# A change to a kernel

A Trainium2 kernel in raw Bass. Each change is traced through the code before it is run; then its result is given, and at the end why.

## The inputs

From the reference program:

~~~python
kernel_name = 'mk_flamingo_gated_d4_seqx_r4_c07a69'
~~~

The reference program's inputs, by name, type and shape:

~~~text
x: float32 [32, 112, 256]
ctx_1024: float32 [32, 375, 256]
mask_BxS2_bk0: bool [32, 375]
mask_BxSxS2_fk0: float32 [32, 112, 375]
mask_BxS2_bf1: bool [32, 375]
mask_BxSxS2_ik1: int32 [32, 112, 375]
g_xattn: float32 [4]
g_ffn: float32 [4]
L0_xattn_Wq: float32 [256, 256]
L0_xattn_bq: float32 [256]
L0_xattn_Wk: float32 [256, 256]
L0_xattn_bk: float32 [256]
L0_xattn_Wo: float32 [256, 256]
L0_xattn_bo: float32 [256]
L0_ffn_Wr: float32 [256, 8]
L0_ffn_norm_w: float32 [8, 256]
L0_ffn_Wg: float32 [8, 256, 512]
L0_ffn_Wu: float32 [8, 256, 512]
L0_ffn_Wd: float32 [8, 512, 256]
L0_ffn_f_norm: float32 [256]
L0_ffn_fWg: float32 [256, 128]
L0_ffn_fWu: float32 [256, 128]
L0_ffn_fWd: float32 [128, 256]
L1_ffn_ew: float32 [6, 3]
L1_ffn_act_w: float32 [6]
L1_ffn_We: float32 [20, 256, 256]
L1_ffn_be: float32 [20, 256]
L1_ffn_Wq: float32 [6, 256, 256]
L1_ffn_Wk: float32 [6, 256, 256]
L1_ffn_Wv: float32 [6, 256, 256]
L1_ffn_Wo: float32 [6, 256, 256]
L1_ffn_ln_g: float32 [256]
L1_ffn_ln_b: float32 [256]
L2_xattn_Wq: float32 [256, 256]
L2_xattn_bq: float32 [256]
L2_xattn_Wk: float32 [256, 256]
L2_xattn_bk: float32 [256]
L2_xattn_Wv: float32 [256, 256]
L2_xattn_bv: float32 [256]
L2_xattn_Wo: float32 [256, 256]
L2_xattn_bo: float32 [256]
L2_ffn_ternary_weight: int32 [256, 256]
L2_ffn_bias: float32 [256]
L2_ffn_act_scale: float32 []
L3_xattn_gamma: float32 [256]
L3_xattn_beta: float32 [256]
L3_ffn_router_w: float32 [8, 256]
L3_ffn_router_b: float32 [8]
L3_ffn_expert_weights: float32 [8, 256, 256]
~~~

## The kernel

This version passes the check below. Parts that the changes do not touch are left out, as marked.

~~~python
import concourse.bass as bass
from concourse import mybir
from itertools import count as counter
F32 = mybir.dt.float32
U32 = mybir.dt.uint32
I32 = mybir.dt.int32
U8 = mybir.dt.uint8
ALU = mybir.AluOpType
ACT = mybir.ActivationFunctionType
AX = mybir.AxisListType
B, S, D, L = 32, 112, 256, 375
P = 128
DC = D // P
# ... lines 14 to 23 left out
def sem(nc, name):
    return nc.alloc_semaphore(f"{name}_{next(SERIAL)}")
# ... lines 26 to 79 left out
def opening_constants(k, w, o, s, pool):
# ... lines 81 to 84 left out
    pool.memset(k.half[:, :], 0.5)
# ... lines 86 to 153 left out
def first_attention(k, m, t):
    nc = k.nc
    CT, XR, AHEAD, LAG = 4, 4, 10, 3
    with nc.cleanup_on_exit():
# ... lines 158 to 166 left out
        w.ctx_t_loaded = [sem(nc, f"ctx_t{j}_loaded") for j in range(CT)]
# ... lines 168 to 186 left out
        LOGITS, PLACES = (k.ps[0:S, ATT, 256 + i * G * E:256 + (i + 1) * G * E] for i in range(2))
# ... lines 188 to 192 left out
        ctx_loaded = [sem(nc, f"ctx{j}_loaded") for j in range(NB)]
# ... lines 194 to 199 left out
        with nc.Block() as block:
            @block.sync
            def _(sp):
                opening_loads(k, w, o, sp)
                sp.wait_ge(o.s["zeros_ready"], 1)
                for j in range(CT, B):
# ... lines 206 to 212 left out
                    if 2 * CT < j <= 2 * CT + E:
# ... lines 214 to 216 left out
                    if j == 2 * NB + E:
# ... lines 218 to 224 left out
            def _(pool):
# ... lines 226 to 250 left out
                def scatter(j):
                    g, turn = divmod(j - 20, G)
# ... lines 253 to 261 left out
                for j in range(B):
# ... lines 263 to 266 left out
                    if j == 4:
                        pool.iota(m.iota_i[:, :], pattern=[[1, E]], base=0, channel_multiplier=0).then_inc(m.s["iota_ready"], 1)
                        pool.iota(m.base_i[:, :], pattern=[[CAPACITY, E]], base=0, channel_multiplier=0).then_inc(m.s["iota_ready"], 1)
# ... lines 270 to 272 left out
                    n, turn = divmod(j - 8, HB)
# ... lines 274 to 289 left out
            def _(dve):
# ... lines 291 to 309 left out
                def mask_scores(j):
                    u, v = j % 2, j % LAG
                    dve.wait_ge(s["scores_done"], j + 1)
                    dve.wait_ge(s["masks_done"], j + 1)
                    if j >= LAG:
                        dve.wait_ge(s["probs_transposed"], j - LAG + 1)
                    dve.tensor_tensor_reduce(out=probs[:, v, :], in0=k.ps[0:S, SCORE + u, 0:L], in1=add[:, u, :], scale=1.0, scalar=BIG,
                                             op0=ALU.add, op1=ALU.min, accum_out=neg_top[:, v:v + 1]).then_inc(s["logits_done"], 1)
# ... lines 318 to 336 left out
                for j in range(B + LAG + 1):
# ... lines 338 to 352 left out
                    if j < B:
                        mask_scores(j)
# ... lines 355 to 369 left out
                    g, turn = divmod(j - 22, G)
# ... lines 371 to 384 left out
            def _(act):
# ... lines 386 to 418 left out
                def copy_xt(b):
                    act.wait_ge(t.s["transposed"], b + 1)
                    act.wait_ge(s["xn_transposed"], min(b + TOKENS + 3, B))
                    n, i = divmod(b, HB)
# ... lines 423 to 455 left out
            def _(pe):
# ... lines 457 to 484 left out
                def transpose_probs(j):
                    u = j % 2
                    pe.wait_ge(s["probs_done"], j + 1)
                    if j:
                        pe.wait_ge(s["probs_t_copied"], j)
                    for r in range(KC):
                        mm = pe.transpose(k.ps[0:KR, PT, r * S:(r + 1) * S], probs[:, j % LAG, r * KR:(r + 1) * KR], k.ident[0:S, 0:S])
                    mm.then_inc(s["probs_transposed"], 1)
# ... lines 493 to 500 left out
                def token_logits(b):
                    g, i = divmod(b, G)
                    n, at = divmod(b, HB)
# ... lines 504 to 509 left out
                    for c in range(DC):
                        mm = pe.matmul(LOGITS[:, i * E:(i + 1) * E], t.xr_t[n][:, c, at * S:(at + 1) * S], m.wr[:, c, :], start=c == 0, stop=c == DC - 1)
                    mm.then_inc(t.s["logits_done"], 1)
                def attend(j):
                    u = j % 2
                    if j < NB:
                        pe.wait_ge(k.ctx_first[j], 16)
                    else:
                        pe.wait_ge(ctx_loaded[j % NB], 16 * (j // NB))
                    pe.wait_ge(s["probs_t_copied"], j + 1)
                    if j:
                        pe.wait_ge(s["att_copied"], j)
                    for a in range(DC):
                        for r in range(KC):
                            mm = pe.matmul(k.ps[:, ATT, a * S:(a + 1) * S], k.ctx_sb[0:KR, j % NB, r, a * P:(a + 1) * P], probs_t[:, u, r, :],
                                           start=r == 0, stop=r == KC - 1)
                    mm.then_inc(s["att_done"], 1)
# ... lines 527 to 540 left out
                for j in range(B + LAG):
# ... lines 542 to 562 left out
                    if 0 <= j - 2 < B:
                        attend(j - 2)
# ... lines 565 to 611 left out
def routed_pieces(j):
    first = j * S
    out = []
    while first < (j + 1) * S:
        t, p = divmod(first, P)
# ... lines 617 to 623 left out
def routed_storage(k, r):
# ... lines 625 to 631 left out
    r.tiles_loaded = [sem(nc, f"tiles{h}_loaded") for h in range(B // NB)]
# ... lines 633 to 655 left out
def masked_storage(k, e):
# ... lines 657 to 661 left out
    e.ctx_t_loaded = [sem(nc, f"ctx_t{j}_loaded") for j in range(MASKED_CT)]
    e.mask_loaded = [sem(nc, f"mask{j}_loaded") for j in range(MASKED_MR)]
# ... lines 664 to 685 left out
def masked_attention(k, r, e):
# ... lines 687 to 691 left out
    with nc.cleanup_on_exit():
# ... lines 693 to 714 left out
        ctx_loaded = [sem(nc, f"ctx{j}_loaded") for j in range(NB)]
        with nc.Block() as block:
# ... lines 717 to 763 left out
            def _(dve):
# ... lines 765 to 770 left out
                def mask_scores(j):
                    u, v = j % 2, j % LAG
                    dve.wait_ge(s["scores_done"], j + 1)
                    dve.wait_ge(s["add_done"], j + 1)
                    if j >= 2:
                        dve.wait_ge(s["logits_done"], j - 1)
                    dve.scalar_tensor_tensor(kept[:, u, :], add[:, u, :], 0.0, k.ps[0:S, SCORE + u, 0:L], ALU.is_equal, ALU.mult).then_inc(s["kept_done"], 1)
                    dve.wait_ge(s["kept_done"], j + 1)
                    if j >= LAG:
                        dve.wait_ge(s["probs_transposed"], j - LAG + 1)
                    dve.tensor_tensor_reduce(out=probs[:, v, :], in0=kept[:, u, :], in1=add[:, u, :], scale=1.0, scalar=BIG,
                                             op0=ALU.add, op1=ALU.min, accum_out=neg_top[:, v:v + 1]).then_inc(s["logits_done"], 1)
# ... lines 783 to 809 left out
                for j in range(B + LAG + 1):
                    if j < B:
                        mask_scores(j)
# ... lines 813 to 887 left out
            def _(pe):
# ... lines 889 to 905 left out
                def transpose_probs(j):
                    u = j % 2
                    pe.wait_ge(s["probs_done"], j + 1)
                    if j >= 2:
                        pe.wait_ge(s["probs_t_copied"], j - 1)
                    for r in range(KC):
                        mm = pe.transpose(k.ps[0:KR, PT + u, r * S:(r + 1) * S], probs[:, j % LAG, r * KR:(r + 1) * KR], k.ident[0:S, 0:S])
                    mm.then_inc(s["probs_transposed"], 1)
                def attend(j):
                    u = j % 2
                    if j >= NB:
                        pe.wait_ge(ctx_loaded[j % NB], 16 * (j // NB))
                    pe.wait_ge(s["probs_t_copied"], j + 1)
                    if j >= 2:
                        pe.wait_ge(s["o_centred"], j - 1)
                    for r in range(KC):
                        mm = pe.matmul(k.ps[0:S, OUT + u, 0:D], probs_t[:, u, r, :], k.ctx_sb[0:KR, j % NB, r, :], start=r == 0, stop=r == KC - 1)
                    mm.then_inc(s["att_done"], 1)
                transpose_xn(0)
                for j in range(B + LAG):
# ... lines 926 to 936 left out
                    if 0 <= j - 2 < B:
                        attend(j - 2)
# ... lines 939 to 945 left out
NODES, HEADS, HD = 6, 8, D // 8
EDGES = 20
PAIR = 2
PS = PAIR * S
# ... lines 950 to 952 left out
def searched_edges():
    first = 0
    out = []
    for c in range(NODES):
        sources = min(c + 1, 5)
        start = c - sources
        out.append(((first + sources - 1, c), (first, start + 1), (first + sources // 2, start + sources // 2 + 1)))
        first += sources
    return out
def searched_storage(k, net):
    nc = k.nc
    net.wq, net.wqh, net.wkh, net.wv, net.wo = (sb(nc, name, [P, NODES, DC, D], F32) for name in ("wq", "wqh", "wkh", "wv", "wo"))
    net.bqh, net.bkh, net.bv, net.bo = (sb(nc, name, [P, NODES, DC], F32) for name in ("bqh", "bkh", "bv", "bo"))
    net.gamma = sb(nc, "gamma", [S, D], F32)
    net.beta = sb(nc, "beta", [S, D], F32)
    net.ew = sb(nc, "ew", [P, NODES * 3], F32)
    net.act_w = sb(nc, "act_w", [P, NODES], F32)
    net.be = sb(nc, "be", [P, EDGES, DC], F32)
    net.be_s = sb(nc, "be_s", [P, NODES, 3, DC], F32)
# ... lines 972 to 975 left out
    net.raw_loaded = [sem(nc, f"raw{c}_loaded") for c in range(NODES)]
    edges = searched_edges()
    def load_raw(sp, n):
        c, i = divmod(n, 5)
# ... lines 980 to 983 left out
E, F, F4, TOP_K, CAPACITY = 8, 512, 128, 2, 1024
# ... lines 985 to 987 left out
HB = G // GH
HS = HB * S
ROWS = E * CAPACITY
TILES = 4
UR = TILES * P
# ... lines 993 to 998 stand in the diff
    w.fwu = sb(nc, "fwu", [P, DC, F4], F32)
    w.fwd = sb(nc, "fwd", [P, D], F32)
    w.f_norm = sb(nc, "f_norm", [P, DC], F32)
    w.wr = sb(nc, "wr", [P, DC, E], F32)
    w.norm = sb(nc, "norm", [P, E, DC], F32)
    w.iota_i = sb(nc, "iota_i", [S, E], I32)
    w.base_i = sb(nc, "base_i", [S, E], I32)
    w.iota = sb(nc, "iota", [S, E], F32)
    w.base = sb(nc, "base", [S, E], F32)
    w.counts = sb(nc, "counts", [S, E], F32)
# ... lines 1009 to 1011 left out
    w.rstd = sb(nc, "rstd", [S, B], F32)
    w.r_inv = sb(nc, "r_inv", [S, B], F32)
    w.xr_scale = sb(nc, "xr_scale", [S, B], F32)
    w.fetch_at = sb(nc, "fetch_at", [S, TOP_K, B], U32)
    w.coef = sb(nc, "coef", [S, TOP_K, B], F32)
# ... lines 1017 to 1022 stand in the diff
def expert_slot(k, w):
    w.wg.append(sb(k.nc, "wg", [P, DC, F], F32))
    w.wu.append(sb(k.nc, "wu", [P, DC, F], F32))
    w.wd.append(sb(k.nc, "wd", [P, FC, D], F32))
def token_half_scales(k, w, pool, n):
# ... lines 1028 to 1032 left out
def token_sizes(k, w, pool, g):
    cut = slice(g * G, (g + 1) * G)
    pool.wait_ge(w.s["vars_scaled"], GH * (g + 1))
    pool.tensor_tensor(w.r_inv[:, cut], w.var_eps[:, cut], k.half[0:S, 0:G], ALU.pow).then_inc(w.s["sizes_done"], 1)
# ... lines 1037 to 1045 left out
def routing_storage(k, w, net):
# ... lines 1047 to 1049 left out
    t.xr = [home[0:S].rearrange("p n c d -> p (n c) d")[:, 0:G, :] for home in homes]
    spare = net.wo[:, :, :, :].rearrange("p n c d -> p (n c d)")
    rests = [home[:, :, :, :].rearrange("p n c d -> p (n c d)")[:, G * D:G * D + DC * HS] for home in homes]
# ... lines 1053 to 1065 left out
    t.logits = piece(G, E)
    t.top = piece(G)
    t.exps = piece(G, E)
    t.total = piece(G)
    t.probs = piece(G, E)
# ... lines 1071 to 1073 left out
    t.route = piece(TOP_K, G, E)
    t.routes = piece(G, E)
    t.group_count = piece(E)
    t.place = piece(G, E)
    t.late = piece(G, E)
    t.picked = piece(2, TOP_K, G, E)
# ... lines 1080 to 1087 left out
    assert taken[0] <= NODES * DC * D
# ... lines 1089 to 1099 left out
def token_norm(k, w, t, dve, x):
    g, j = divmod(x, G)
    dve.wait_ge(w.s["xr_scales_done"], x // HB + 1)
    dve.tensor_scalar(t.xr[g][:, j, :], k.x_sb[:, x, :], w.mean_var[:, x, 0:1], w.xr_scale[:, x:x + 1], ALU.subtract, ALU.mult).then_inc(t.s["normed"], 1)
def token_shift(k, w, t, dve, g, at):
# ... lines 1105 to 1107 left out
    dve.tensor_tensor(t.logits, at.rearrange("p (g e) -> p g e", g=G), each(w.r_inv[:, cut], E), ALU.mult).then_inc(t.s["logits_taken"], 1)
    dve.wait_ge(t.s["logits_taken"], g + 1)
    linked(t, dve, dve.tensor_reduce(t.top, t.logits, AX.X, ALU.max))
    dve.tensor_tensor(t.logits, t.logits, each(t.top, E), ALU.subtract).then_inc(t.s["logits_read"], 1)
# ... lines 1112 to 1114 left out
def token_pick(k, w, t, dve, g):
# ... lines 1116 to 1118 left out
    linked(t, dve, dve.tensor_tensor(t.probs, t.exps, each(t.total, E), ALU.mult))
# ... lines 1120 to 1126 left out
    for r in range(TOP_K):
        ins = dve.tensor_tensor(t.route[:, r, :, :], w.iota[:, :].unsqueeze(1).broadcast_to([S, G, E]), each(t.best_f[:, :, r], E), ALU.is_equal)
# ... lines 1129 to 1132 left out
def token_places(k, w, t, pe, g, at):
# ... lines 1134 to 1137 left out
    pe.matmul(at.rearrange("p (g e) -> p g e", g=G), k.ones[0:S, 0:S], w.counts[:, :].unsqueeze(1).broadcast_to([S, G, E]), start=False, stop=False)
    for j in range(G - 1):
        mm = pe.matmul(at[:, (j + 1) * E:G * E].rearrange("p (g e) -> p g e", e=E), k.ones[0:S, 0:S],
                       t.routes[:, j, :].unsqueeze(1).broadcast_to([S, G - 1 - j, E]), start=False, stop=j == G - 2)
    mm.then_inc(t.s["places_done"], 1)
def token_rows(k, w, t, dve, g, at):
# ... lines 1144 to 1146 left out
    ins = dve.scalar_tensor_tensor(t.place, place_ps, float(CAPACITY - 1), w.base[:, :].unsqueeze(1).broadcast_to([S, G, E]), ALU.min, ALU.add)
# ... lines 1148 to 1156 left out
def token_scatter(k, t, pool, g, n):
    j, r = divmod(n, TOP_K)
# ... lines 1159 to 1177 left out
def token_self(k, t, dve, x):
    g, j = divmod(x, G)
    at = k.x_sb[:, x, :]
    dve.scalar_tensor_tensor(at, t.xr[g][:, j, :], t.self_gain[:, j:j + 1], at, ALU.mult, ALU.add).then_inc(t.s["self_added"], 1)
def shared_storage(k, q, pad, free):
# ... lines 1183 to 1188 left out
    q.LOGITS = k.ps[0:S, q.LOGITS_BANK, 0:G * E]
    names = "last_transposed last_copied gate_done gated_done up_done hidden_done down_done added"
    q.s = {n: sem(nc, n) for n in names.split()}
LAST = B // G - 1
# ... lines 1193 to 1205 left out
def shared_vectors(k, w, t, q, dve, PLACES):
    s = q.s
    def hide(n):
        g, h = divmod(n, GH)
# ... lines 1210 to 1213 left out
        if g >= 2:
            dve.wait_ge(s["down_done"], HB // 2 * (n - 3))
        dve.tensor_tensor(q.hidden[:, g % 2, h, :], q.gated[:, h, :], k.ps[:, q.UP, 0:HS], ALU.mult).then_inc(s["hidden_done"], 1)
    def add_shared(n):
        g, h = divmod(n, GH)
        for j in range(h * HB, (h + 1) * HB):
            x = k.x_sb[:, g * G + j, :]
            pair, u = divmod(g * G + j, 2)
            if u == 0:
                dve.wait_ge(s["down_done"], pair + 1)
# ... lines 1224 to 1255 left out
def shared_scalars(k, t, q, act):
    s = q.s
    def copy(n):
        h, c = divmod(n, DC)
# ... lines 1260 to 1275 left out
def shared_products(k, w, t, q, pe, PLACES):
    s = q.s
    xr_t = t.xr_t + [q.last_t[:, h, :, :] for h in range(GH)]
    def transpose(n):
        h, c = divmod(n, DC)
# ... lines 1281 to 1291 left out
    def route_rows(h):
# ... lines 1293 to 1295 left out
        for i in range(HB):
            j = h * HB + i
            for c in range(DC):
                mm = pe.matmul(q.LOGITS[:, j * E:(j + 1) * E], q.last_t[:, h, c, i * S:(i + 1) * S], w.wr[:, c, :], start=c == 0, stop=c == DC - 1)
# ... lines 1300 to 1307 left out
        for bank, weights, read, done in ((q.GATE, w.fwg, "gated_done", "gate_done"), (q.UP, w.fwu, "hidden_done", "up_done")):
# ... lines 1309 to 1313 left out
    def down(n):
        g, h = divmod(n, GH)
# ... lines 1316 to 1318 left out
        for p in range(HB // 2):
# ... lines 1320 to 1325 left out
            mm.then_inc(s["down_done"], 1)
# ... lines 1327 to 1347 left out
def run_experts(k, w, net):
    nc = k.nc
    UNITS_E = CAPACITY // UR
    N = E * UNITS_E
    with nc.cleanup_on_exit():
# ... lines 1353 to 1357 left out
        rows_in = [sem(nc, f"rows{u}_in") for u in range(N)]
        rows_out = [sem(nc, f"rows{u}_out") for u in range(N)]
        names = "transposed rows_copied gate_done gated_done up_done hidden_done down_done out_copied"
        s = {n: sem(nc, n) for n in names.split()}
        RT, GATE, UP, DOWN = 0, 2, 4, 6
        with nc.Block() as block:
            @block.sync
            def _(sp):
                for u in range(N + 2):
                    if u < N:
# ... lines 1368 to 1370 left out
                    if u == 1:
                        for e in range(1, EXPERT_RING):
                            load_expert(k, w, sp, e)
                    if u >= 2:
                        sp.wait_ge(s["out_copied"], 2 * (u - 1))
                        sp.dma_start(k.outputs[(u - 2) * UR:(u - 1) * UR, :].rearrange("(p t) d -> p t d", p=P), out[:, u % 2, :, :]).then_inc(rows_out[u - 2], 16)
                    e, last = divmod(u - 1 - UNITS_E, UNITS_E)
# ... lines 1378 to 1383 stand in the diff
                for u in range(N):
                    sp.wait_ge(rows_out[u], 16)
            @block.gpsimd
            def _(pool):
                for t, name in ((net.ew[:, :], "L1_ffn_ew"), (net.act_w[:, :], "L1_ffn_act_w")):
# ... lines 1389 to 1393 left out
                for c, edges in enumerate(searched_edges()):
# ... lines 1395 to 1399 left out
                for c in range(NODES):
# ... lines 1401 to 1403 left out
                pool.wait_ge(net.s["ends_scaled"], 2 * NODES)
                pool.wait_ge(net.s["rows_scaled"], 2)
                pool.wait_ge(net.s["be_scaled"], 3 * NODES)
            @block.scalar
            def _(act):
                def copy_rows(u):
                    if u == 0:
                        act.wait_ge(w.s["norms_loaded"], 16 * E)
# ... lines 1412 to 1414 left out
                    for c in range(DC):
                        ins = act.activation(rows_t[:, u % 2, c, :], k.ps[:, RT + c, :], ACT.Copy, scale=w.norm[:, u // UNITS_E, c:c + 1])
                    ins.then_inc(s["rows_copied"], 1)
                copy_rows(0)
                for n in range(N * FC):
# ... lines 1420 to 1423 left out
                    if n % FC == 2 and n // FC + 1 < N:
                        copy_rows(n // FC + 1)
            @block.vector
            def _(dve):
                def copy_out(u):
                    if u >= 2:
                        dve.wait_ge(rows_out[u - 2], 16)
                    for b in range(2):
                        dve.wait_ge(s["down_done"], 2 * u + b + 1)
                        dve.tensor_copy(out[:, u % 2, 2 * b:2 * b + 2, :], k.ps[:, DOWN + b, :].rearrange("p (t d) -> p t d", t=2)).then_inc(s["out_copied"], 1)
                for n in range(N * FC):
                    u, f = divmod(n, FC)
                    dve.wait_ge(s["gated_done"], n + 1)
                    dve.wait_ge(s["up_done"], n + 1)
                    if u >= 2 and f == 0:
                        dve.wait_ge(s["down_done"], 2 * (u - 1))
# ... lines 1440 to 1442 left out
                copy_out(N - 1)
            @block.tensor
            def _(pe):
# ... lines 1446 to 1453 left out
                def down(u):
                    for t in range(TILES):
                        if t % 2 == 0 and u:
                            pe.wait_ge(s["out_copied"], 2 * (u - 1) + t // 2 + 1)
                        for f in range(FC):
                            if t == 0:
                                pe.wait_ge(s["hidden_done"], u * FC + f + 1)
                            mm = pe.matmul(k.ps[:, DOWN + t // 2, t % 2 * D:(t % 2 + 1) * D], hidden[:, u % 2, f, t * P:(t + 1) * P],
                                           w.wd[u // UNITS_E % EXPERT_RING][:, f, :], start=f == 0, stop=f == FC - 1)
                        if t % 2:
                            mm.then_inc(s["down_done"], 1)
                transpose(0)
                for n in range(N * FC):
                    u, f = divmod(n, FC)
                    e = u // UNITS_E
# ... lines 1469 to 1473 left out
                    for c in range(DC):
                        mm = pe.matmul(k.ps[:, GATE + n % 2, :], w.wg[e % EXPERT_RING][:, c, f * P:(f + 1) * P], rows_t[:, u % 2, c, :], start=c == 0, stop=c == DC - 1)
# ... lines 1476 to 1478 left out
                    for c in range(DC):
                        mm = pe.matmul(k.ps[:, UP + n % 2, :], w.wu[e % EXPERT_RING][:, c, f * P:(f + 1) * P], rows_t[:, u % 2, c, :], start=c == 0, stop=c == DC - 1)
# ... lines 1481 to 1483 left out
                    if f == 1 and u + 1 < N:
                        transpose(u + 1)
                down(N - 1)
def gathered_attention(k, w, net):
    nc = k.nc
    SCALE = D ** -0.5
# ... lines 1490 to 1496 stand in the diff
    with nc.cleanup_on_exit():
        mask_in = sb(nc, "mask_in", [S, MR, 2, L], F32)
        ctx_t = sb(nc, "ctx_t", [P, CT, DC, L], F32)
        fetched = sb(nc, "fetched", [S, FR, TOP_K, D], F32)
        minus_one = sb(nc, "minus_one", [S, 1], F32)
# ... lines 1502 to 1516 left out
        edge_t = sb(nc, "edge_t", [P, EDGE_RING, DC, D], F32)
        XNT, SCORE, PT, OUT, PRODUCT, BIAS = 0, 1, 3, 4, 6, 7
        OUT_BIAS = PRODUCTS * DC
        def product_bank(q):
            return OUT if q < FIRST and q % 2 else PRODUCT
# ... lines 1522 to 1525 left out
        fetch_loaded = [sem(nc, f"fetch{j}_loaded") for j in range(FR)]
        edge_loaded = [sem(nc, f"edge{j}_loaded") for j in range(EDGE_RING)]
        ctx_loaded = [sem(nc, f"ctx{j}_loaded") for j in range(NB)]
        ctx_t_loaded = [sem(nc, f"ctx_t{j}_loaded") for j in range(CT)]
        mask_loaded = [sem(nc, f"mask{j}_loaded") for j in range(MR)]
        with nc.Block() as block:
            @block.sync
            def _(sp):
# ... lines 1534 to 1537 left out
                def load_ctx_t(j):
                    if j >= CT:
                        sp.wait_ge(s["scores_done"], j - CT + 1)
                    sp.dma_start(ctx_t[:, j % CT, :, :], k.ctx_t_dram[j]).then_inc(ctx_t_loaded[j % CT], 16)
                def load_ctx(j):
                    sp.wait_ge(s["att_done"], j - NB + 1)
# ... lines 1544 to 1554 stand in the diff
                    if j % 2 == 0:
                        load_masks(j // 2)
                    load_ctx_t(j)
                    if j >= NB:
                        load_ctx(j)
                for j in range(NB):
# ... lines 1561 to 1586 left out
            def _(dve):
# ... lines 1588 to 1605 left out
                def mask_scores(j):
                    u, v = j % 2, j % LAG
                    dve.wait_ge(s["scores_done"], j + 1)
                    dve.wait_ge(s["keep_done"], j + 1)
                    if j >= 2:
                        dve.wait_ge(s["logits_done"], j - 1)
                    dve.scalar_tensor_tensor(kept[:, u, :], k.ps[0:S, SCORE + u, 0:L], -1.0, keep[:, u, :], ALU.add, ALU.mult).then_inc(s["kept_done"], 1)
                    dve.wait_ge(s["kept_done"], j + 1)
                    dve.wait_ge(s["add_done"], j + 1)
                    if j >= LAG:
                        dve.wait_ge(s["probs_transposed"], j - LAG + 1)
                    dve.tensor_tensor_reduce(out=probs[:, v, :], in0=kept[:, u, :], in1=add[:, u, :], scale=1.0, scalar=BIG,
                                             op0=ALU.add, op1=ALU.min, accum_out=neg_top[:, v:v + 1]).then_inc(s["logits_done"], 1)
# ... lines 1619 to 1634 left out
                def copy_biases():
                    dve.wait_ge(s["products_done"], PRODUCTS)
# ... lines 1637 to 1639 left out
                def add_out_biases():
                    dve.wait_ge(s["out_biases_done"], 1)
                    dve.tensor_tensor(net.bo[:, :, :], k.ps[:, BIAS, OUT_BIAS:OUT_BIAS + NODES * DC].rearrange("p (c a) -> p c a", a=DC), net.be_s[:, :, 0, :],
# ... lines 1643 to 1652 left out
                for j in range(B + LAG + 1):
                    if j < B:
                        mask_scores(j)
# ... lines 1656 to 1671 left out
            def _(act):
# ... lines 1673 to 1703 left out
                def copy_product(q):
                    c, i = divmod(q, 3)
                    act.wait_ge(s["products_done"], q + 1)
                    act.activation((net.wqh, net.wkh, net.wv)[i][:, c, :, :], k.ps[:, product_bank(q), :].rearrange("p (a d) -> p a d", a=DC), ACT.Copy,
# ... lines 1708 to 1711 left out
                for q in range(FIRST):
                    copy_product(q)
                copy_xn(0)
                for j in range(B + LAG):
# ... lines 1716 to 1724 left out
                    if j < HALVES and j % DC == DC - 1:
                        copy_product(j // DC + FIRST)
                act.wait_ge(s["products_copied"], PRODUCTS)
            @block.tensor
            def _(pe):
# ... lines 1730 to 1745 left out
                def transpose_probs(j):
                    pe.wait_ge(s["probs_done"], j + 1)
                    if j >= 1:
                        pe.wait_ge(s["probs_t_copied"], j)
                    for r in range(KC):
                        mm = pe.transpose(k.ps[0:KR, PT, r * S:(r + 1) * S], probs[:, j % LAG, r * KR:(r + 1) * KR], k.ident[0:S, 0:S])
                    mm.then_inc(s["probs_transposed"], 1)
                def attend(j):
                    u = j % 2
                    if j >= NB:
                        pe.wait_ge(ctx_loaded[j % NB], 16 * (j // NB))
                    pe.wait_ge(s["probs_t_copied"], j + 1)
                    if j == 0:
                        pe.wait_ge(s["products_copied"], FIRST)
                    if j >= 2:
                        pe.wait_ge(s["residual_done"], j - 1)
                    for r in range(KC):
                        mm = pe.matmul(k.ps[0:S, OUT + u, 0:D], probs_t[:, u, r, :], k.ctx_sb[0:KR, j % NB, r, :], start=r == 0, stop=r == KC - 1)
                    mm.then_inc(s["att_done"], 1)
                def multiply_half(q, a):
                    c, i = divmod(q, 3)
# ... lines 1767 to 1777 stand in the diff
                        mm = pe.matmul(k.ps[:, BIAS, at:at + 1], raw[:, c, m, a * P:(a + 1) * P], net.be_s[:, c, i, m:m + 1],
                                       start=m == 0, stop=m == DC - 1)
                    if a == DC - 1:
                        mm.then_inc(s["products_done"], 1)
                def multiply_out_biases():
                    pe.wait_ge(s["biases_copied"], 3)
                    for c in range(NODES):
# ... lines 1785 to 1789 left out
                for q in range(FIRST):
# ... lines 1791 to 1793 left out
                for j in range(B + LAG):
# ... lines 1795 to 1800 left out
                    if 0 <= j - 2 < B:
                        attend(j - 2)
                    if j < HALVES:
                        multiply_half(j // DC + FIRST, j % DC)
                    if j == HALVES + 4:
                        multiply_out_biases()
# ... lines 1807 to 1812 stand in the diff
        for _ in range(1, EXPERT_RING):
            expert_slot(k, w)
        run_experts(k, w, net)
H2, HD2 = 16, D // 16
VW = 32
UNIT = 4
UNITS = H2 // UNIT
QSCALE = HD2 ** -0.5
PARITIES = 2
def many_headed_storage(k, m):
# ... lines 1823 to 1832 left out
    m.ctx_t_loaded = [sem(nc, f"ctx_t{j}_loaded") for j in range(2)]
def searched_network(k, w, m):
    nc = k.nc
    edges = searched_edges()
    with nc.cleanup_on_exit():
# ... lines 1838 to 1847 left out
        nodes = sb(nc, "nodes", [P, NODES, DC, NB * S], F32)
        last = sb(nc, "last", [P, 2, DC, PS], F32)
# ... lines 1850 to 1859 left out
        ROUND_ITEMS = NODES * STREAMS
# ... lines 1861 to 1863 left out
        def place(m):
            r, i = divmod(m, ROUND_ITEMS)
# ... lines 1866 to 1870 left out
        def output_slot(c, st, g):
            return last[:, g % 2, :, :] if c == NODES - 1 else node_slot(c + 1, st)
# ... lines 1873 to 1884 left out
        with nc.Block() as block:
# ... lines 1886 to 2097 left out
            def _(pe):
# ... lines 2099 to 2109 left out
                def transpose_final(g):
                    pe.wait_ge(s["node_done"], last_item(g) + 1)
                    for b in range(PAIR):
                        for a in range(DC):
                            mm = pe.transpose(k.ps[0:S, ODD, b * D + a * P:b * D + (a + 1) * P], last[:, g % 2, a, b * S:(b + 1) * S], k.ident[:, :])
# ... lines 2115 to 2146 left out
                def transpose_probs(m, b):
                    pe.wait_ge(s["probs_normed"], m + 1)
                    if m or b:
                        pe.wait_ge(s["probs_t_copied"], PAIR * m + b)
                    for h in range(HEADS):
                        mm = pe.transpose(k.ps[0:S, PT + h // 4, h % 4 * S:(h % 4 + 1) * S],
                                          probs[:, m % 2, h % 4, b * HQ + h // 4, :], k.ident[0:S, 0:S])
                    mm.then_inc(s["probs_transposed"], 1)
# ... lines 2155 to 2183 left out
                def attend(m):
                    pe.wait_ge(s["qh_copied"], min(m + 3, ITEMS))
                    if m:
                        pe.wait_ge(s["att_copied"], m)
                        pe.wait_ge(s["node_done"], m)
                    for b in range(PAIR):
                        pe.wait_ge(s["probs_t_copied"], PAIR * m + b + 1)
                        for h in range(HEADS):
                            rows = slice(h % 4 * HD, (h % 4 + 1) * HD)
                            at = h // 4 * PS + b * S
                            mm = pe.matmul(k.ps[rows, EVEN, at:at + S], v[:, m % 3, b, h * HD:(h + 1) * HD], probs_t[:, b, h, :],
                                           start=True, stop=True)
                    mm.then_inc(s["att_done"], 1)
                for g in range(STREAMS):
                    transpose_input(g)
                for t in range(SLOTS):
# ... lines 2200 to 2217 left out
                    if 0 <= t - 2 < ITEMS:
                        attend(t - 2)
# ... lines 2220 to 2257 left out
def many_headed_attention(k, w, f):
    nc = k.nc
    with nc.cleanup_on_exit():
# ... lines 2261 to 2273 left out
        probs = sb(nc, "probs", [S, 3, UNIT, L], F32)
        neg_top = sb(nc, "neg_top", [S, 3, UNIT], F32)
        probs_t = sb(nc, "probs_t", [KR, 2, UNIT, KC, S], F32)
# ... lines 2277 to 2280 left out
        SCORE, PT, ATT, SMALL = 0, 4, 6, 7
        N = B * UNITS
        FIRST, LAST = -UNITS, N + UNITS + 1
        names = ("stats_done mean_done eps_added rstd_done normed bias_added mask_copied masks_done xn_transposed xn_t_copied q_done q_masked "
                 "gbo_done gbo_added gbo_ready v_wiped v_ready k_done k_copied v01_done v01_copied v2_done v2_copied scores_done logits_done probs_done head_transposed even_copied odd_copied "
                 " att_done raw_copied raw_transposed inv_done att_normed att_transposed att_t_copied out_done residual_done")
        s = {n: sem(nc, n) for n in names.split()}
        with nc.Block() as block:
# ... lines 2289 to 2331 left out
            def _(dve):
# ... lines 2333 to 2337 left out
                    dve.bn_aggr(mean_var[:, j % 2, :], stats[:, j % 2, :]).then_inc(s["mean_done"], 1)
                def mask_q(j):
                    dve.wait_ge(s["q_done"], j + 1)
                    if j == 0:
                        dve.wait_ge(w.s["scale_ready"], 1)
                    for a in range(DC):
# ... lines 2344 to 2356 stand in the diff
                    dve.wait_ge(s["head_transposed"], UNIT * n + h + 1)
                    if n >= 2:
                        dve.wait_ge(s["att_done"], n - 1)
                    dve.tensor_copy(probs_t[:, n % 2, h, :, :].rearrange("p r t -> p (r t)"), k.ps[0:KR, PT, 0:KC * S]).then_inc(s["even_copied"], 1)
                def norm_att(j):
                    raw = k.ps[0:S, SMALL, :].rearrange("p (h e) -> p h e", h=H2)
                    dve.wait_ge(s["raw_transposed"], j + 1)
                    dve.reciprocal(inv_sum[:, :], raw[:, :, HD2]).then_inc(s["inv_done"], 1)
# ... lines 2365 to 2367 left out
                    half = H2 // DC
                    for a in range(DC):
                        heads = slice(a * half, (a + 1) * half)
                        ins = dve.tensor_tensor(att[:, a * P:(a + 1) * P].rearrange("p (h r e) -> p r h e", h=UNIT, r=2),
                                                raw[:, heads, 0:HD2].rearrange("p (r h) e -> p r h e", r=2),
                                                inv_sum[:, heads].rearrange("p (r h) -> p r h", r=2).unsqueeze(3).broadcast_to([S, 2, UNIT, HD2]),
                                                ALU.mult)
                    ins.then_inc(s["att_normed"], 1)
# ... lines 2376 to 2389 left out
                        dve.wait_ge(w.s["rows_loaded"], 64)
                        dve.wait_ge(s["gbo_done"], 1)
                        dve.tensor_tensor(w.gbo, k.ps[0:S, ATT, 0:D], w.gbo, ALU.add).then_inc(s["gbo_added"], 1)
                        dve.wait_ge(s["gbo_added"], 1)
                        dve.tensor_scalar(w.gbo, w.gbo, k.tg[0:S, 2:3], None, ALU.mult).then_inc(s["gbo_ready"], 1)
# ... lines 2395 to 2411 stand in the diff
                        dve.wait_ge(s["residual_done"], j - 2)
                        ternary_statistics(k, f, dve, j - 3)
                    if u == 1 and j == 6:
                        dve.wait_ge(f.s["rows_loaded"], 48)
                        dve.tensor_scalar(f.scale[:, :], f.scale[:, :], 1e-5, None, ALU.max).then_inc(f.s["scale_cut"], 1)
# ... lines 2417 to 2420 left out
            def _(act):
                def exp(n, half):
                    u = n % 3
                    for h in range(2 * half, 2 * half + 2):
                        act.wait_ge(s["logits_done"], UNIT * n + h + 1)
                        act.activation(probs[:, u, h, :], probs[:, u, h, :], ACT.Exp, bias=neg_top[:, u, h:h + 1], scale=-1.0).then_inc(s["probs_done"], 1)
                def copy_odd(n, h):
                    act.wait_ge(s["head_transposed"], UNIT * n + h + 1)
                    if n >= 2:
                        act.wait_ge(s["att_done"], n - 1)
                    act.activation(probs_t[:, n % 2, h, :, :].rearrange("p r t -> p (r t)"), k.ps[0:KR, PT + 1, 0:KC * S], ACT.Copy).then_inc(s["odd_copied"], 1)
# ... lines 2432 to 2437 left out
                def copy_v01(j):
                    act.wait_ge(s["v01_done"], j + 1)
                    if j < 2:
                        act.wait_ge(s["v_ready"], j + 1)
                    if j >= 2:
                        act.wait_ge(s["att_done"], (j - 1) * UNITS)
                    act.activation(w.v[:, j % 2, 0:2, :, 0:HD2], k.ps[0:KR, SMALL, :].rearrange("p (r h e) -> p r h e", r=2, h=H2), ACT.Copy).then_inc(s["v01_copied"], 1)
# ... lines 2445 to 2449 left out
                def copy_raw(j):
                    act.wait_ge(s["att_done"], (j + 1) * UNITS)
                    act.activation(att_raw[:, :, :], k.ps[:, ATT, 0:UNITS * S].rearrange("p (u t) -> p u t", u=UNITS), ACT.Copy).then_inc(s["raw_copied"], 1)
                def copy_att_t(j):
                    act.wait_ge(s["att_transposed"], j + 1)
                    act.activation(att_t[:, :, :], k.ps[:, SMALL, 0:DC * S].rearrange("p (a t) -> p a t", a=DC), ACT.Copy).then_inc(s["att_t_copied"], 1)
                for n in range(FIRST, LAST):
                    j, u = divmod(n, UNITS)
                    if 0 <= n - 1 < N:
# ... lines 2459 to 2482 stand in the diff
                    j, u = divmod(n, UNITS)
                    a, parity = divmod(u, PARITIES)
                    pe.wait_ge(s["q_masked"], j + 1)
                    pe.wait_ge(s["k_copied"], DC * (j + 1))
                    if n:
                        pe.wait_ge(s["logits_done"], UNIT * n)
                    for h in range(UNIT):
# ... lines 2490 to 2492 left out
                def attend(n):
                    j, u = divmod(n, UNITS)
                    a, parity = divmod(u, PARITIES)
                    pe.wait_ge(s["v01_copied"], j + 1)
                    pe.wait_ge(s["v2_copied"], j + 1)
                    pe.wait_ge(s["even_copied"], 2 * n + 2)
                    pe.wait_ge(s["odd_copied"], 2 * n + 2)
                    if n == 0:
                        pe.wait_ge(s["gbo_ready"], 1)
                    if u == 0 and j:
                        pe.wait_ge(s["raw_copied"], j)
                    for r in range(KC):
                        for h in range(UNIT):
                            mm = pe.matmul(k.ps[h * VW:(h + 1) * VW, ATT, u * S:(u + 1) * S], w.v[:, j % 2, r, 8 * a + 2 * h + parity, :],
                                           probs_t[:, n % 2, h, r, :], start=r == 0, stop=r == KC - 1)
                    mm.then_inc(s["att_done"], 1)
                def transpose_probs(n, half):
                    for h in range(2 * half, 2 * half + 2):
                        pe.wait_ge(s["probs_done"], UNIT * n + h + 1)
                        if 2 * n + half:
                            pe.wait_ge(s["odd_copied" if h % 2 else "even_copied"], 2 * n + half)
                        for r in range(KC):
                            mm = pe.transpose(k.ps[0:KR, PT + h % 2, r * S:(r + 1) * S], probs[:, n % 3, h, r * KR:(r + 1) * KR], k.ident[0:S, 0:S])
                        mm.then_inc(s["head_transposed"], 1)
                def project_out(j):
                    pe.wait_ge(s["att_t_copied"], j + 1)
                    if j + 2 < B:
                        pe.wait_ge(s["v01_copied"], j + 3)
# ... lines 2521 to 2523 left out
                def project_v2(j):
                    pe.wait_ge(s["v01_copied"], j + 1)
# ... lines 2526 to 2552 left out
                def transpose_raw(j):
                    pe.wait_ge(s["raw_copied"], j + 1)
                    pe.wait_ge(s["k_copied"], DC * min(j + 3, B))
                    pe.wait_ge(s["v2_copied"], min(j + 2, B))
                    if j >= 1:
                        pe.wait_ge(s["residual_done"], j)
                    for u in range(UNITS):
                        mm = pe.transpose(k.ps[0:S, SMALL, u * P:(u + 1) * P], att_raw[:, u, :], k.ident[:, :])
# ... lines 2561 to 2573 stand in the diff
                                           start=c == 0, stop=c == DC - 1)
                    mm.then_inc(s["v01_done"], 1)
                pe.wait_ge(w.s["weights_loaded"], 64)
                pe.wait_ge(w.s["bv_spread"], 1)
                for c in range(DC):
                    mm = pe.matmul(k.ps[0:S, ATT, 0:D], w.bv_wide[:, c, :], w.wo_t[:, c, :], start=c == 0, stop=c == DC - 1)
                mm.then_inc(s["gbo_done"], 1)
                for n in range(FIRST, LAST):
# ... lines 2582 to 2599 stand in the diff
                        transpose_xn(j + 1)
                    if u == 1 and j + 1 < B:
# ... lines 2602 to 2611 stand in the diff
    nc = k.nc
    PAIRS = B // 2
    AHEAD = 6
    XT, OUT, OUTS = 0, 2, 4
    with nc.cleanup_on_exit():
        names = ("normed clipped rounded transposed copied masked guarded out_done residual_done")
        s = {n: sem(nc, n) for n in names.split()}
        ctx_loaded = [sem(nc, f"ctx{j}_loaded") for j in range(NB)]
# ... lines 2620 to 2730 left out
def routed_layer(k, r):
    nc = k.nc
    with nc.cleanup_on_exit():
# ... lines 2734 to 2754 left out
        with nc.Block() as block:
# ... lines 2756 to 2887 left out
            def _(pe):
# ... lines 2889 to 2891 left out
                def experts(j):
                    for e in range(0, E3, TWO):
                        for u in range(2):
                            at = (j // 2 * (E3 // TWO) + e // TWO) * 2 + u
                            if at >= YB:
                                before = at - YB
                                pair, w = divmod(before, E3)
# ... lines 2899 to 2918 left out
def build(nc, k):
    k.nc = nc
    with nc.cleanup_on_exit(), nc.allow_non_contiguous_dma(reason="bias vectors as columns"):
# ... lines 2922 to 2927 left out
        k.half = sb(nc, "half", [P, 16], F32)
# ... lines 2929 to 2935 left out
        k.x_loaded = [sem(nc, f"x{j}_loaded") for j in range(NB)]
# ... lines 2937 to 2941 left out
        k.ps = nc.alloc_psum_tensor("ps", [P, 8, 512], F32)
# ... lines 2943 to 3004 left out
def kernel(**inputs):
# ... lines 3006 to 3026 left out
    k.we_t_dram = nc.dram_tensor("in_L1_ffn_We_T_dram", we_t.shape, F32, kind="ExternalInput").ap()
# ... lines 3028 to 3031 left out
~~~

## The check

Each version is built for the chip and then run in the instruction-level simulator with its race detector on. The run must end, and the outputs must be finite and agree with the reference within bounds. A version can fail by a data race, a semaphore race, a deadlock, NaN or inf, wrong values, a read of memory that it has not written, or a refusal by the build. The simulator fills memory that was never written with NaN and refuses most reads of bytes that still belong to an earlier tile.

## Change 1, to the kernel above

~~~diff
--- before.py
+++ after.py
@@ -993,6 +993,7 @@
 RMS_EPS = 1e-6
 DROPPED = 65536.0
 EXPERT_RING = 3
+EARLY_EDGES = 6
 def mixture_weights(k, w):
     nc = k.nc
     w.fwg = sb(nc, "fwg", [P, DC, F4], F32)
@@ -1017,6 +1018,7 @@
     w.wg, w.wu, w.wd = [], [], []
     expert_slot(k, w)
     w.expert_loaded = [sem(nc, f"expert{e}_loaded") for e in range(E)]
+    w.early_loaded = [sem(nc, f"early{q}_loaded") for q in range(EARLY_EDGES)]
     names = ("shared_loaded norms_loaded iota_ready gate_scaled up_scaled stats_done mean_done vars_scaled xr_scales_done sizes_done vars_shifted "
              "token_rstd_done r_invs_done")
     w.s = {n: sem(nc, n) for n in names.split()}
@@ -1378,6 +1380,11 @@
                     if last == 0 and 0 <= e < E - EXPERT_RING:
                         sp.wait_ge(s["down_done"], 2 * UNITS_E * (e + 1))
                         load_expert(k, w, sp, e + EXPERT_RING)
+                    if last == 0 and e == E - 2:
+                        sp.wait_ge(s["down_done"], 2 * UNITS_E * (e + 1))
+                        for q in range(EARLY_EDGES):
+                            c, i = divmod(q, 3)
+                            sp.dma_start(early_edge(w, q), k.we_t_dram[searched_edges()[c][i][0]]).then_inc(w.early_loaded[q], 16)
                     for n in range(2 * (u - 2), min(2 * (u - 1), 5 * NODES)):
                         if u >= 2:
                             net.load_raw(sp, n)
@@ -1490,7 +1497,7 @@
     STEEP = 1e7
     CT, MR, LAG, XR, FR = 4, 3, 3, 4, 5
     START, SCALE_LAG = 6, 2
-    EDGE_RING, FIRST, PRODUCTS = 6, 6, 3 * NODES
+    EDGE_RING, FIRST, PRODUCTS = 6, EARLY_EDGES, 3 * NODES
     HALVES = DC * (PRODUCTS - FIRST)
     edges = searched_edges()
     mask_dram = k.inputs["mask_BxSxS2_fk0"]
@@ -1544,11 +1551,9 @@
                     sp.dma_start(k.ctx_sb[:, j % NB, :, :], k.inputs["ctx_1024"][j % B]).then_inc(ctx_loaded[j % NB], 16)
                 def load_edge(q):
                     c, i = divmod(q, 3)
-                    if q >= EDGE_RING:
+                    if q >= FIRST + EDGE_RING:
                         sp.wait_ge(s["products_done"], q - EDGE_RING + 1)
                     sp.dma_start(edge_t[:, q % EDGE_RING, :, :], k.we_t_dram[edges[c][i][0]]).then_inc(edge_loaded[q % EDGE_RING], 16)
-                for q in range(FIRST):
-                    load_edge(q)
                 for j in range(B):
                     if CT <= j < CT + PRODUCTS - FIRST:
                         load_edge(j - CT + FIRST)
@@ -1767,11 +1772,15 @@
                     raw = (net.wqh, net.wkh, net.wv)[i]
                     if a == 0:
                         pe.wait_ge(net.raw_loaded[c], 80)
-                        pe.wait_ge(edge_loaded[q % EDGE_RING], 16 * (q // EDGE_RING + 1))
+                        if q < FIRST:
+                            pe.wait_ge(w.early_loaded[q], 16)
+                        else:
+                            pe.wait_ge(edge_loaded[q % EDGE_RING], 16 * ((q - FIRST) // EDGE_RING + 1))
                         if q >= 2:
                             pe.wait_ge(s["products_copied"], q - 1 if q <= FIRST else q)
+                    edge = early_edge(w, q) if q < FIRST else edge_t[:, q % EDGE_RING, :, :]
                     for m in range(DC):
-                        pe.matmul(k.ps[:, product_bank(q), a * D:(a + 1) * D], edge_t[:, q % EDGE_RING, m, a * P:(a + 1) * P], raw[:, c, m, :],
+                        pe.matmul(k.ps[:, product_bank(q), a * D:(a + 1) * D], edge[:, m, a * P:(a + 1) * P], raw[:, c, m, :],
                                   start=m == 0, stop=m == DC - 1)
                     at = q * DC + a
                     for m in range(DC):
@@ -1807,6 +1816,10 @@
 def load_expert(k, w, sp, e):
     for t, name in ((w.wg, "L0_ffn_Wg"), (w.wu, "L0_ffn_Wu"), (w.wd, "L0_ffn_Wd")):
         sp.dma_start(t[e % EXPERT_RING][:, :, :], k.inputs[name][e]).then_inc(w.expert_loaded[e], 16)
+def early_edge(w, q):
+    slot = (E - 2) % EXPERT_RING
+    home = (w.wg, w.wu, w.wd)[q // 2][slot][:, :, :].rearrange("p c f -> p (c f)")
+    return home[:, q % 2 * DC * D:(q % 2 + 1) * DC * D].rearrange("p (c d) -> p c d", c=DC)
 def mixture_of_experts(k, w, net):
     nc = k.nc
     with nc.cleanup_on_exit():
@@ -2344,13 +2357,13 @@
                         ins = dve.scalar_tensor_tensor(q_t[:, j % 2, a, :, :], k.ps[:, SMALL, a * S:(a + 1) * S].unsqueeze(1).broadcast_to([P, PARITIES, S]),
                                                        w.bq[:, a:a + 1], w.q_scale.unsqueeze(2).broadcast_to([P, PARITIES, S]), ALU.add, ALU.mult)
                     ins.then_inc(s["q_masked"], 1)
-                def mask_scores(n):
+                def mask_scores(n, half):
                     j, u = n // UNITS, n % 3
                     dve.wait_ge(s["scores_done"], n + 1)
                     dve.wait_ge(s["masks_done"], j + 1)
                     if n >= 3:
                         dve.wait_ge(s["head_transposed"], UNIT * (n - 2))
-                    for h in range(UNIT):
+                    for h in range(2 * half, 2 * half + 2):
                         dve.tensor_tensor_reduce(out=probs[:, u, h, :], in0=k.ps[0:S, SCORE + h, 0:L], in1=add[:, j % 2, :], scale=1.0, scalar=BIG,
                                                  op0=ALU.add, op1=ALU.min, accum_out=neg_top[:, u, h:h + 1]).then_inc(s["logits_done"], 1)
                 def copy_even(n, h):
@@ -2395,17 +2408,19 @@
                 for n in range(FIRST, LAST):
                     j, u = divmod(n, UNITS)
                     if 0 <= n < N:
-                        mask_scores(n)
+                        mask_scores(n, 0)
+                    if 0 <= n - 2 < N:
+                        copy_even(n - 2, 0)
+                    if 0 <= n < N:
+                        mask_scores(n, 1)
                     if u == 0 and 0 <= j - 2 < B:
                         residual(j - 2)
                     if 0 <= n - 2 < N:
-                        copy_even(n - 2, 0)
+                        copy_even(n - 2, 2)
                     if u == 1 and j + 1 < B:
                         mask_q(j + 1)
                     if u == 2 and 0 <= j - 1 < B:
                         norm_att(j - 1)
-                    if 0 <= n - 2 < N:
-                        copy_even(n - 2, 2)
                     if u == 3 and j + 3 < B:
                         statistics(j + 3)
                     if u == 3 and 0 <= j - 3 < EARLY:
@@ -2459,24 +2474,24 @@
                         exp(n - 1, 1)
                     if 0 <= n < N:
                         exp(n, 0)
+                    if 0 <= n - 2 < N:
+                        copy_odd(n - 2, 1)
+                    if u == 2 and 0 <= j - 1 < B:
+                        copy_raw(j - 1)
                     if u == 1 and j + 1 < B:
                         copy_k(j + 1, 0)
                     if u == 2 and j + 1 < B:
                         copy_k(j + 1, 1)
-                    if u == 2 and 0 <= j - 1 < B:
-                        copy_raw(j - 1)
-                    if u == 3 and 0 <= j - 1 < B:
-                        copy_att_t(j - 1)
+                    if u == 3 and j + 1 < B:
+                        copy_v01(j + 1)
                     if 0 <= n - 2 < N:
-                        copy_odd(n - 2, 1)
+                        copy_odd(n - 2, 3)
                     if u == 0 and 0 <= j < B:
                         copy_v2(j)
                     if u == 0 and j + 1 < B:
                         copy_xn(j + 1)
-                    if u == 3 and j + 1 < B:
-                        copy_v01(j + 1)
-                    if 0 <= n - 2 < N:
-                        copy_odd(n - 2, 3)
+                    if u == 3 and 0 <= j - 1 < B:
+                        copy_att_t(j - 1)
             @block.tensor
             def _(pe):
                 def scores(n):
@@ -2561,13 +2576,14 @@
                     mm.then_inc(s["raw_transposed"], 1)
                 def transpose_att(j):
                     pe.wait_ge(s["att_normed"], j + 1)
+                    pe.wait_ge(s["v01_copied"], min(j + 3, B))
                     for a in range(DC):
                         mm = pe.transpose(k.ps[:, SMALL, a * S:(a + 1) * S], att[:, a * P:(a + 1) * P], k.ident[0:S, 0:S])
                     mm.then_inc(s["att_transposed"], 1)
                 def project_v01(j):
                     pe.wait_ge(s["k_copied"], DC * (j + 1))
                     if j >= 2:
-                        pe.wait_ge(s["att_t_copied"], j - 1)
+                        pe.wait_ge(s["att_normed"], j - 1)
                     for r in range(2):
                         for c in range(DC):
                             mm = pe.matmul(k.ps[0:KR, SMALL, r * D:(r + 1) * D], w.ctx_t[j % 2][:, c, r * KR:(r + 1) * KR], w.wv_t[:, c, :],
@@ -2582,18 +2598,20 @@
                     j, u = divmod(n, UNITS)
                     if 0 <= n < N:
                         scores(n)
+                    if 0 <= n - 3 < N:
+                        attend(n - 3)
+                    if 0 <= n - 2 < N:
+                        transpose_probs(n - 2, 0)
                     if u == 0 and 0 <= j - 2 < B:
                         project_out(j - 2)
                     if u == 1 and j + 1 < B:
                         project_k(j + 1, 0)
                     if u == 2 and j + 1 < B:
                         project_k(j + 1, 1)
-                    if u == 3 and 0 <= j - 1 < B:
-                        transpose_att(j - 1)
-                    if 0 <= n - 3 < N:
-                        attend(n - 3)
+                    if u == 3 and j + 1 < B:
+                        project_v01(j + 1)
                     if 0 <= n - 2 < N:
-                        transpose_probs(n - 2, 0)
+                        transpose_probs(n - 2, 1)
                     if u == 0 and 0 <= j < B:
                         project_v2(j)
                     if u == 0 and j + 1 < B:
@@ -2602,10 +2620,8 @@
                         project_q(j + 1)
                     if u == 2 and 0 <= j - 1 < B:
                         transpose_raw(j - 1)
-                    if u == 3 and j + 1 < B:
-                        project_v01(j + 1)
-                    if 0 <= n - 2 < N:
-                        transpose_probs(n - 2, 1)
+                    if u == 3 and 0 <= j - 1 < B:
+                        transpose_att(j - 1)
 MAX_INT = 127.0
 ROUND = 1.5 * 2.0 ** 23
 def ternary_layer(k, f, e, r):
~~~

### Trace

1. Hunks, in order.
- `EARLY_EDGES = 6`; `w.early_loaded`, six new semaphores.
- `run_experts`, sync queue: six edge DMAs into the `w.wg/wu/wd` slot given by `early_edge`, after a `down_done` wait.
- `gathered_attention`: `FIRST` renamed to the same value 6; the six opening `load_edge` calls are removed; the ring wait now starts at `q >= 12`; `multiply_half` chooses between `early_edge` and `edge_t`, and its wait counts change.
- `early_edge` is defined.
- Many-headed vector queue: `mask_scores` is split in halves, `copy_even` moves.
- Many-headed scalar queue: `copy_odd`, `copy_raw`, `copy_v01`, `copy_att_t` move.
- Many-headed tensor queue: `attend` and the first probability transposes move up; `project_v01` and `transpose_att` swap on bank `SMALL` (7), with changed waits.

2. When are the early DMAs issued? `UNITS_E` = 1024/512 = 2 and N = 16. `e, last = divmod(u - 3, 2)` gives (6, 0) at u = 15, once, inside `range(18)`. The wait is `down_done >= 2*2*7 = 28`. Two increments per unit make that units 0..13, so expert 6 (units 12, 13) is finished. The total is 32, so it is reachable. The last gate and up products of unit 13 precede `down(13)` on the tensor queue, because `down` waits for `hidden_done`; the Trainium skill states that matmuls complete in program order. Expert 7 sits in slot 7 % 3 = 1. The target is 6 % 3 = 0, and `load_expert` loads only up to expert 7, so nothing refills slot 0.

3. Is slot 0 alive in `gathered_attention`? Slots 1 and 2 are made in `mixture_of_experts` under `cleanup_on_exit`, while slot 0 comes from `mixture_weights`, together with `w.coef` and `w.fetch_at`. Choosing slot 0 avoids the scoped slots. The build lines that nest the scopes are left out; the printed ones put slot 0 beside tensors that outlive the expert scope.

4. Shapes. `wg`, `wu`: 2*512 = 1024 elements per partition. `wd`: `FC` is taken as 512/128 = 4, so 4*256 = 1024. An edge is 2*256 = 512. q = 0..5 gives tensor q//2 and half q%2: 0:512 or 512:1024, disjoint and in range. The resulting [P, 2, 256] view is the shape of an `edge_t` slot. The DRAM index `searched_edges()[c][i][0]` equals the former one for c = 0, 1.

5. Do the early DMAs cross the block end unsafely? Only `rows_out` is awaited there. The reader waits `early_loaded[q] >= 16`, one semaphore per DMA. That closes it.

6. Ring after the change. q = 6..11 are the first fills of slots 0..5, with nothing older to guard. q = 12 refills slot 0 and waits `products_done >= 7`, i.e. product 6. q = 17 waits 12, product 11. Reader: q = 6 waits 16*(0+1) = 16, q = 12 waits 32, q = 17 waits 32. Each semaphore gets two increments of 16. The second is issued after a product that had already passed the first wait, so no shared count in flight.

7. Can the sync queue stall? At j = 10 it loads q = 12 and needs product 6, which the tensor queue finishes at its trip j = 1. Edge 6 is issued at sync trip 4 before `load_ctx_t(4)`. The old waits were stronger for q = 6..11. No new cycle.

8. Many-headed bank 7. New tensor order over round j: out(j-2), v2(j), xn(j+1), k0(j+1), q(j+1), k1(j+1), raw(j-1), v01(j+1), att(j-1). Is raw(j-1) read before v01(j+1) overwrites it? `norm_att(j-1)` brings `att_normed` to j; `project_v01(j+1)` waits `att_normed >= j`. At v01(2), round 1: raw(0), waits 1. v01(1) has no raw before it and waits `k_copied >= 4`, the last k1(1). Closed.

9. Is v01(j+1) read before att(j-1) overwrites it? `transpose_att(j-1)` waits `min(j+2, B)` on `v01_copied`; copy_v01(j+1) brings j+2. Round 1: att(0) waits 3, v01(2) copied. Round 31: att(30) waits 32, and there is no v01(32); raw(30) is covered by `att_normed >= 31`. Round 32: att(31) waits 32. Reachable.

10. Then out(j-1), next round, waits `att_t_copied >= j`, so att(j-1) is read. v2 follows out as before, and the waits inside v2 are partly left out; but att's reader is already behind the wait in out. v2(0) and v2(1) have no att before them and wait for v01's copy.

11. Does the swap deadlock? At u = 3 scalar runs odd h=1, copy_v01(j+1), odd h=3, copy_att_t(j-1). Tensor runs tp half 0, v01(j+1), tp half 1, att(j-1). Same sequence, and att's wait on copy_v01 is met by an earlier scalar item. v01 waits for `norm_att(j-1)`, the end of vector's u = 2 trip, whose `raw_transposed` comes from tensor's u = 2 trip. No cycle.

12. u = 2: scalar runs odd 1, copy_raw(j-1), copy_k 1, odd 3. `copy_raw(j-1)` needs `att_done >= 4j`, attend(4j-1), which tensor issues at n = 4j+2 before tp half 0. `att_raw` was last read by transpose_raw(j-2), a round earlier on the tensor queue, hence finished before attend(4j-1) completes. transpose_raw(j-1) needs `k_copied >= 2(j+2)`, copied in this same trip. Fine.

13. u = 0: vector runs mask half 0, even 0, mask half 1, residual(j-2), even 2. Tensor runs tp half 0, out, tp half 1. The residual needs out, and out precedes tp half 1. u = 1: k0, tp half 1, q on tensor; copy_k 0 precedes odd 3 on scalar; even 2 precedes mask_q. Both orders agree.

14. Split masks. Increments of `logits_done` stay in order h = 0..3 on one queue. Between halves, `copy_even(n-2, 0)` waits for transpose half 0 of n-2. That needs `probs_done` for n-2, produced in trips n-2 and n-1, not mask half 1 of n. Transposing h=0 waits `even_copied >= 2(n-2)`, from trip n-1. scores(n) waits `logits_done >= 4n`, so both halves of n-1 are over before banks 0..3 change.

15. Reuse of `probs` slot n%3: both halves wait `head_transposed >= 4(n-2)`, all heads of n-3. `neg_top` is covered too, since the transposes waited for the exps. `probs_t` slot: the copy for n' waits `att_done >= n'-1`, attend(n'-2), tensor trip n'+1, before trip n'+2.

16. attend(n-3) is now earlier: it waits `even_copied` and `odd_copied >= 2(n-3)+2`, both from trip n-1. Its first unit of sample j' waits `raw_copied >= j'`, made at trip 4j'+2, against attend at 4j'+3. copy_v01(j+1) waits `att_done >= 4j`, attend(4j-1) at trip 4j+2, before 4j+3.

17. Ends: n runs -4..N+4. At j = B: raw(B-1) at u = 2, att(B-1) at u = 3; at n = N+4 out(B-1) and residual(B-1). All partners have the same guards.

18. Weighing. No fault is found. The riskiest new access is v01(j+1) overwriting raw(j-1) in bank 7, closed by `pe.wait_ge(s["att_normed"], j - 1)`, with att after v01 closed by the `min(j + 3, B)` wait. What stays open is unseen: scope nesting for slot 0, six more semaphores, and left-out waits in k, q, v2. The forecast is a pass.

Verdict before the run: it passes the check (chance of passing: 87 in 100).

### Result

The version passed the check. It also gave the right result on a Trainium2 chip.

## Why change 1 passed

A near version read memory that it had not written, or went out of bounds:

~~~text
RuntimeError: Attempt to read data for sbuf tensor wg_229 (id: 89) accessed memory that's potentially conflicting with
  - ctx_t_278 (line 27, 
~~~

From that version to this one:

~~~diff
--- before.py
+++ after.py
@@ -1381,5 +1381,5 @@
                         sp.wait_ge(s["down_done"], 2 * UNITS_E * (e + 1))
                         load_expert(k, w, sp, e + EXPERT_RING)
-                    if last == 0 and e == E - EXPERT_RING:
+                    if last == 0 and e == E - 2:
                         sp.wait_ge(s["down_done"], 2 * UNITS_E * (e + 1))
                         for q in range(EARLY_EDGES):
@@ -1818,5 +1818,5 @@
         sp.dma_start(t[e % EXPERT_RING][:, :, :], k.inputs[name][e]).then_inc(w.expert_loaded[e], 16)
 def early_edge(w, q):
-    slot = (E - EXPERT_RING) % EXPERT_RING
+    slot = (E - 2) % EXPERT_RING
     home = (w.wg, w.wu, w.wd)[q // 2][slot][:, :, :].rearrange("p c f -> p (c f)")
     return home[:, q % 2 * DC * D:(q % 2 + 1) * DC * D].rearrange("p (c d) -> p c d", c=DC)
~~~

The easiest place to break was the home of the early edges. They are written near the end of `run_experts` but read in `gathered_attention`, after the expert scope has closed.

Only the first slot outlives that scope. `mixture_weights` makes it with its single `expert_slot(k, w)`. The other two come from `for _ in range(1, EXPERT_RING)` under `mixture_of_experts`' `cleanup_on_exit`.

`slot = (E - 2) % EXPERT_RING` is 6 % 3 = 0, the surviving slot. The near version had `(E - EXPERT_RING) % EXPERT_RING`, 5 % 3 = 2, a scoped slot. `gathered_attention` then allocated `ctx_t`, and the message reports a read of `wg_229` conflicting with `ctx_t_278`. The matmul reading `early_edge` is the likely reader. The deciding rule, that most reads of bytes that still belong to another tensor are refused, comes from the message and the stated check.

The trigger moved with the slot. `e == E - 2` fires at u = 15 and waits `down_done >= 28`, so expert 6 has finished with slot 0. Expert 7 sits in slot 1, and nothing refills slot 0. Each edge has its own `early_loaded` semaphore and its reader waits for 16, which the Trainium skill gives as the full DMA completion count.

In the many-headed pass, bank `SMALL` stays ordered by the new `att_normed` and `v01_copied` waits.

The trace in hindsight. The forecast was right. Step 3 decided it: it separated slot 0 from the slots made under `cleanup_on_exit`, which is what the near version's failure confirms. Step 2 gave the matching release, 28. Step 3 leaned on left-out nesting lines; the pass settles that slot 0 lives long enough in the simulator. Step 4 took `FC` as 4 from a line not printed, step 13 guessed the body of `residual`, and step 10 left part of v2's waits open. The pass shows no fault from these, nor from the six added semaphores. The chip's right result is reported separately.

To carry over. When data is prefetched into a retired ring slot for a later phase, check which scope allocated that slot and whether it is still open at the last read. Check too that the wait covers the slot's last user.
